# A change to a kernel

A Trainium2 kernel in raw Bass. Each change is traced through the code before it is run; then its result is given, and at the end why.

## The kernel

This version passes the check below. Lines that stand in the diff are not repeated here, as marked.

~~~python
import concourse.bass as bass
from concourse import mybir
from contextlib import ExitStack
def cross_attention(nc, x_rows, x_cols, ctx_rows, ctx_cols, w_text, b_text, w_audio, w_audio_t, b_audio, b_audio_col,
                    w_out, b_out, g1, beta1, g2, beta2, g_out, beta_out, out):
    f32 = mybir.dt.float32
    f32r = mybir.dt.float32r
    ALU = mybir.AluOpType
    ACT = mybir.ActivationFunctionType
    AX = mybir.AxisListType
    P = 128
    BATCHES, _, ROWS_H = x_rows.shape
    H = w_out.shape[1]
    D = w_audio.shape[0]
    T = ROWS_H // H
    L = T * P
    KH = H // P
    KD = D // P
    assert T == 4 and KH == 4 and L == 512
    SCALE = float(H) ** -0.5
    EPS = 1e-5
    DMA = 16
    def done(b, per_batch, i):
        return b * per_batch + (i + 1)
    ctx = ExitStack()
    with ctx:
        def sb(name, shape, dt=f32):
            return ctx.enter_context(nc.sbuf_tensor(name, shape, dt))
        def sem(name):
            return ctx.enter_context(nc.semaphore(name))
        wt_hi, wt_lo = sb("wt_hi", [P, KH, H], f32r), sb("wt_lo", [P, KH, H], f32r)
        wa_hi, wa_lo = sb("wa_hi", [P, KD, H], f32r), sb("wa_lo", [P, KD, H], f32r)
        wv_hi, wv_lo = sb("wv_hi", [P, KD, H], f32r), sb("wv_lo", [P, KD, H], f32r)
        bt_row, ba_row = sb("bt_row", [P, H]), sb("ba_row", [P, H])
        res_row = sb("res_row", [P, H])
        go_row, be_row = sb("go_row", [P, H]), sb("be_row", [P, H])
        cols = sb("cols", [P, 5, KH])
        G1, BETA1, G2, BETA2, BA = range(5)
        ident = sb("ident", [P, P])
        consts = sb("consts", [P, 4, T])
        MINUS_HALF, INV_H, EPSILON, ZERO = (consts[:, i, :] for i in range(4))
        w_mean = sb("w_mean", [P, KH + KD + 2])
        xT_in, cT_in = sb("xT_in", [P, KH, L]), sb("cT_in", [P, KD, L])
        c_in = sb("c_in", [P, T, D])
        y = sb("y", [P, T, H])
        xT_hi, xT_lo = sb("xT_hi", [P, KH, L], f32r), sb("xT_lo", [P, KH, L], f32r)
        cT_hi, cT_lo = sb("cT_hi", [P, KD, L], f32r), sb("cT_lo", [P, KD, L], f32r)
        c_hi, c_lo = sb("c_hi", [P, T, D], f32r), sb("c_lo", [P, T, D], f32r)
        q_rows, k_rows = sb("q_rows", [P, T, H]), sb("k_rows", [P, T, H])
        work = sb("work", [P, KH, L])
        squares_out = sb("squares_out", [P, 2, H], mybir.dt.bfloat16)
        qT_hi, qT_lo = sb("qT_hi", [P, KH, L], f32r), sb("qT_lo", [P, KH, L], f32r)
        kT_hi, kT_lo = sb("kT_hi", [P, KH, L], f32r), sb("kT_lo", [P, KH, L], f32r)
        pT_hi, pT_lo = sb("pT_hi", [P, T, L], f32r), sb("pT_lo", [P, T, L], f32r)
        pcT_hi, pcT_lo = sb("pcT_hi", [P, KD, L], f32r), sb("pcT_lo", [P, KD, L], f32r)
        q_sq, q_var, q_rstd = sb("q_sq", [P, T]), sb("q_var", [P, T]), sb("q_rstd", [P, T])
        k_sq, k_var, k_rstd = sb("k_sq", [P, T]), sb("k_var", [P, T]), sb("k_rstd", [P, T])
        s_max, s_bias = sb("s_max", [P, T]), sb("s_bias", [P, T])
        p_sum, p_inv = sb("p_sum", [P, T]), sb("p_inv", [P, T])
        y_bn, y_mv = sb("y_bn", [P, T, 6]), sb("y_mv", [P, T, 2])
        y_var, y_rstd = sb("y_var", [P, T]), sb("y_rstd", [P, T])
        y_mr, y_bias = sb("y_mr", [P, T]), sb("y_bias", [P, T])
        bank = [ctx.enter_context(nc.psum_tensor(f"bank{i}", [P, 512], f32)) for i in range(8)]
        A, B = bank[0:4], bank[4:8]
# ... lines 65 to 77 stand in the diff
        s_wvmm, s_resmm = sem("wv_product"), sem("res_product")
        s_wvhi, s_wvlo, s_res = sem("wv_hi_made"), sem("wv_lo_made"), sem("res_row_made")
        s_xTin, s_cTin, s_cin, s_xin = sem("xT_landed"), sem("cT_landed"), sem("c_landed"), sem("x_landed")
        s_xThi, s_xTlo = sem("xT_hi_made"), sem("xT_lo_made")
        s_cThi, s_cTlo = sem("cT_hi_made"), sem("cT_lo_made")
        s_chi, s_clo = sem("c_hi_made"), sem("c_lo_made")
        s_xres = sem("x_plus_res")
        s_tmm, s_tc, s_tsq, s_tvar, s_trs, s_qn = (
            sem("text_product"), sem("text_centred"), sem("text_squares"), sem("q_var_made"),
            sem("q_rstd_made"), sem("q_normed"))
        s_amm, s_ac, s_asq, s_avar, s_ars, s_kn = (
            sem("audio_product"), sem("audio_centred"), sem("audio_squares"), sem("k_var_made"),
            sem("k_rstd_made"), sem("k_normed"))
        s_qtr, s_qaff, s_qhi, s_qlo = sem("qT_in_psum"), sem("qT_affine"), sem("qT_hi_made"), sem("qT_lo_made")
        s_ktr, s_kaff, s_khi, s_klo = sem("kT_in_psum"), sem("kT_affine"), sem("kT_hi_made"), sem("kT_lo_made")
        s_smm, s_smax, s_sbias, s_exp = (
            sem("scores_product"), sem("scores_max"), sem("scores_bias"), sem("exp_made"))
        s_pinv = sem("p_inv_made")
        s_ptr, s_phi, s_plo = sem("pT_in_psum"), sem("pT_hi_made"), sem("pT_lo_made")
        s_pcmm, s_pchi, s_pclo = sem("p_ctx_product"), sem("pcT_hi_made"), sem("pcT_lo_made")
        s_omm, s_y, s_ybn, s_ymv = (
            sem("output_product"), sem("y_summed"), sem("y_bn_stats"), sem("y_mean_var"))
        s_yvar, s_yrs, s_ymr, s_ybias = sem("y_var_made"), sem("y_rstd_made"), sem("y_mr_made"), sem("y_bias_made")
        s_yn, s_yg, s_yout = sem("y_normed"), sem("y_scaled"), sem("y_finished")
        s_stored = sem("out_stored")
        block = ctx.enter_context(nc.Block())
        @block.sync
        def _(sp):
            def load_xT(b):
                sp.dma_start(xT_in[:, :, :], x_cols[b, :, :]
                             .rearrange("p (c l) -> p c l", c=KH)).then_inc(s_xTin, DMA)
            def load_cT(b):
                sp.dma_start(cT_in[:, :, :], ctx_cols[b, :, :]
                             .rearrange("p (c l) -> p c l", c=KD)).then_inc(s_cTin, DMA)
            def load_c(b):
                sp.dma_start(c_in[:, :, :], ctx_rows[b, :, :]
                             .rearrange("p (t d) -> p t d", t=T)).then_inc(s_cin, DMA)
# ... lines 115 to 125 stand in the diff
            sp.wait_ge(s_resmm, 1)
# ... lines 127 to 170 stand in the diff
            def transposes(src, c, psum, ready):
                for t in range(T):
                    last = nc.tensor.transpose(psum[:, t * P:(t + 1) * P], src[:, t, c * P:(c + 1) * P], ident[:, :])
                last.then_inc(ready, 1)
            def query_t(b, reused=True):
                pe.wait_ge(s_qn, done(b, T, T - 1))
                for c in range(KH):
                    if reused:
                        pe.wait_ge(s_plo, done(b - 1, T, c))
                    transposes(q_rows, c, A[c], s_qtr)
            def key_t(b):
                pe.wait_ge(s_kn, done(b, T, T - 1))
                for c in range(KH):
                    pe.wait_ge(s_qaff, done(b, KH, c))
# ... lines 185 to 193 stand in the diff
                    transposes(work, j, A[j], s_ptr)
            def probs_ctx(b, next1=True):
                pe.wait_ge(s_clo, done(b, 1, 0))
                pe.wait_ge(s_plo, done(b, T, T - 1))
                for i in range(KD):
                    if next1:
                        pe.wait_ge(s_ac, done(b + 1, T, i))
                    else:
                        pe.wait_ge(s_y, done(b - 1, T, T - 1))
                    d = slice(i * P, (i + 1) * P)
                    ch, cl = (lambda j: c_hi[:, j, d]), (lambda j: c_lo[:, j, d])
# ... lines 205 to 217 stand in the diff
                for k in range(KH):
# ... lines 219 to 232 stand in the diff
                scores(b)
                if next1:
                    text(b + 1, reused=not first)
                probs_t(b)
                if next1:
                    audio(b + 1)
                    query_t(b + 1)
                probs_ctx(b, next1)
                if next1:
                    key_t(b + 1)
                output(b)
            step(0, first=True)
            with pe.Fori(1, BATCHES - 1) as b:
                step(b)
# ... lines 247 to 268 stand in the diff
            def squares(b, centred, rows, sums, ready):
                for t in range(T):
                    if t >= 2:
                        act.wait_ge(ready, done(b, T, t - 2))
                    act.wait_ge(centred, done(b, T, t))
                    nc.scalar.activation(squares_out[:, t % 2, :], rows[:, t, :], ACT.Square,
                                         accum_out=sums[:, t:t + 1]).then_inc(ready, 1)
            def text_squares(b):
                squares(b, s_tc, q_rows, q_sq, s_tsq)
            def audio_squares(b):
                squares(b, s_ac, k_rows, k_sq, s_asq)
            def normed(b, rows, rstd, rstd_made, ready):
                act.wait_ge(rstd_made, done(b, 1, 0))
                for t in range(T):
                    nc.scalar.activation(rows[:, t, :], rows[:, t, :], ACT.Copy,
                                         scale=rstd[:, t:t + 1]).then_inc(ready, 1)
            def affine_t(b, in_psum, g, beta, ready, free=None):
                for c in range(KH):
                    if free is not None:
                        act.wait_ge(free, done(b, KH, c))
                    act.wait_ge(in_psum, done(b, KH, c))
                    nc.scalar.activation(work[:, c, :], A[c][:, :], ACT.Identity, scale=cols[:, g, c:c + 1],
                                         bias=cols[:, beta, c:c + 1]).then_inc(ready, 1)
            def exps(b):
                for t in range(T):
                    act.wait_ge(s_sbias, done(b, T, t))
                    nc.scalar.activation(work[:, t, :], A[t][:, :], ACT.Exp, scale=SCALE,
                                         bias=s_bias[:, t:t + 1],
                                         accum_out=p_sum[:, t:t + 1]).then_inc(s_exp, 1)
            def probs_hi(b):
                for j in range(T):
                    act.wait_ge(s_ptr, done(b, T, j))
                    nc.scalar.activation(pT_hi[:, j, :], A[j][:, :], ACT.Copy).then_inc(s_phi, 1)
            def probs_ctx_hi(b):
# ... lines 303 to 330 stand in the diff
                cut_c(b)
                exps(b)
                if next1:
                    text_squares(b + 1)
                probs_hi(b)
                if next1:
                    normed(b + 1, q_rows, q_rstd, s_trs, s_qn)
                    audio_squares(b + 1)
                    affine_t(b + 1, s_qtr, G1, BETA1, s_qaff)
                    normed(b + 1, k_rows, k_rstd, s_ars, s_kn)
                probs_ctx_hi(b)
                if next1:
# ... lines 343 to 349 stand in the diff
            step(BATCHES - 2, next2=False)
            step(BATCHES - 1, next1=False, next2=False)
        @block.vector
# ... lines 353 to 374 stand in the diff
                                        ALU.subtract).then_inc(s_clo, 1)
            def add_bias(b, product, rows, bias, ready):
                for t in range(T):
                    dve.wait_ge(product, done(b, T, t))
                    nc.vector.tensor_tensor(rows[:, t, :], B[t][:, :], bias[:, :], ALU.add).then_inc(ready, 1)
            def score_max(b, t):
                dve.wait_ge(s_smm, done(b, T, t))
                nc.vector.reduce_max(s_max[:, t:t + 1], A[t][:, :], AX.X).then_inc(s_smax, 1)
                dve.wait_ge(s_smax, done(b, T, t))
                nc.vector.tensor_scalar(s_bias[:, t:t + 1], s_max[:, t:t + 1], -SCALE, None,
                                        ALU.mult).then_inc(s_sbias, 1)
            def inverse_sums(b):
                dve.wait_ge(s_exp, done(b, T, T - 1))
                nc.vector.reciprocal(p_inv[:, :], p_sum[:, :]).then_inc(s_pinv, 1)
            def cut_transposed(b, made, hi_made, lo_made, hi, lo):
                for c in range(KH + 1):
                    if c < KH:
                        dve.wait_ge(made, done(b, KH, c))
                        nc.vector.tensor_copy(hi[:, c, :], work[:, c, :]).then_inc(hi_made, 1)
                    if c:
                        dve.wait_ge(hi_made, done(b, KH, c - 1))
                        nc.vector.tensor_tensor(lo[:, c - 1, :], work[:, c - 1, :], f(hi[:, c - 1, :]),
                                                ALU.subtract).then_inc(lo_made, 1)
            def probs_lo(b):
                for j in range(T):
                    dve.wait_ge(s_phi, done(b, T, j))
                    nc.vector.tensor_tensor(pT_lo[:, j, :], A[j][:, :], f(pT_hi[:, j, :]),
                                            ALU.subtract).then_inc(s_plo, 1)
            def probs_ctx_lo(b):
                for i in range(KD):
# ... lines 405 to 411 stand in the diff
                    dve.wait_ge(s_omm, done(b, T, t))
                    nc.vector.scalar_tensor_tensor(out=y[:, t, :], in0=B[t][:, :], scalar=p_inv[:, t:t + 1],
                                                   in1=y[:, t, :], op0=ALU.mult, op1=ALU.add).then_inc(s_y, 1)
                    dve.wait_ge(s_y, done(b, T, t))
                    nc.vector.bn_stats(y_bn[:, t, :], y[:, t, :]).then_inc(s_ybn, 1)
# ... lines 417 to 452 stand in the diff
                    cut_cT(b + 1)
                score_max(b, 1)
                cut_c(b)
                score_max(b, 2)
                score_max(b, 3)
                if next1:
                    add_bias(b + 1, s_tmm, q_rows, bt_row, s_tc)
                inverse_sums(b)
                probs_lo(b)
                if next1:
                    add_bias(b + 1, s_amm, k_rows, ba_row, s_ac)
                    cut_transposed(b + 1, s_qaff, s_qhi, s_qlo, qT_hi, qT_lo)
                probs_ctx_lo(b)
                if next1:
# ... lines 467 to 473 stand in the diff
            step(BATCHES - 2, next2=False)
            step(BATCHES - 1, next1=False, next2=False)
        @block.gpsimd
        def _(pool):
# ... lines 478 to 483 stand in the diff
            def inverse_deviation(b, sums, sums_made, var, var_made, rstd, rstd_made):
                pool.wait_ge(sums_made, done(b, T, T - 1))
                nc.gpsimd.tensor_tensor(var[:, :], sums[:, :], INV_H, ALU.mult).then_inc(var_made, 1)
                pool.wait_ge(var_made, done(b, 2, 0))
                nc.gpsimd.tensor_tensor(var[:, :], var[:, :], EPSILON, ALU.add).then_inc(var_made, 1)
                pool.wait_ge(var_made, done(b, 2, 1))
                nc.gpsimd.tensor_tensor(rstd[:, :], var[:, :], MINUS_HALF, ALU.pow).then_inc(rstd_made, 1)
            def text_deviation(b):
                inverse_deviation(b, q_sq, s_tsq, q_var, s_tvar, q_rstd, s_trs)
            def audio_deviation(b):
                inverse_deviation(b, k_sq, s_asq, k_var, s_avar, k_rstd, s_ars)
            def add_residual(b):
                pool.wait_ge(s_xin, DMA * (b + 1))
# ... lines 497 to 516 stand in the diff
            pool.wait_ge(s_res, 1)
            def step(b, next1=True):
                if next1:
                    text_deviation(b + 1)
# ... lines 521 to 527 stand in the diff
            step(BATCHES - 1, next1=False)
def kernel(**inputs):
    import numpy as _np
    import concourse.bacc as _bacc
    from concourse import mybir as _mybir
    from concourse.bass_utils import run_bass_kernel_spmd as _run
    P = 128
    x = _np.asarray(inputs["x"])
    c = _np.asarray(inputs["ctx_768"])
    def rows(a):
        n, r, d = a.shape
        return a.reshape(n, P, (r // P) * d)
    def columns(a):
        n, r, d = a.shape
        return a.reshape(n, P, r // P, d // P, P).transpose(0, 4, 3, 2, 1).reshape(n, P, (d // P) * r)
    def column(v):
        return v.reshape(-1, P).T
    w = {k.removeprefix("L0_xattn_"): _np.asarray(v) for k, v in inputs.items()}
    given = {
        "x_rows": rows(x), "x_cols": columns(x), "ctx_rows": rows(c), "ctx_cols": columns(c),
        "w_text": w["W_text"], "b_text": w["b_text"], "w_audio": w["W_audio"], "w_audio_t": w["W_audio"].T,
        "b_audio": w["b_audio"], "w_out": w["W_out"], "b_out": w["b_out"],
        "g1": column(w["g1"]), "beta1": column(w["beta1"]), "g2": column(w["g2"]), "beta2": column(w["beta2"]),
        "b_audio_col": column(w["b_audio"]), "g_out": w["g_out"], "beta_out": w["beta_out"],
    }
    nc = _bacc.Bacc("TRN2", target_bir_lowering=False, num_devices=1)
    arrays, aps = {}, {}
    for name, a in given.items():
        a = _np.ascontiguousarray(a)
        arrays[f"in_{name}"] = a
        aps[name] = nc.dram_tensor(f"in_{name}", a.shape, _mybir.dt.from_np(a.dtype), kind="ExternalInput").ap()
    n, r, d = x.shape
    aps["out"] = nc.dram_tensor("out_rows", (n, P, (r // P) * d), _mybir.dt.float32, kind="ExternalOutput").ap()
    cross_attention(nc, **aps)
    res = _run(nc, [arrays], core_ids=[0])
    return res.results[0]["out_rows"].reshape(n, r, d)
~~~

## The check

Each version is built for the chip and then run in the instruction-level simulator with its race detector on. The run must end, and the outputs must be finite and agree with the reference within bounds. A version can fail by a data race, a semaphore race, a deadlock, NaN or inf, wrong values, a read of memory that it has not written, or a refusal by the build. The simulator fills memory that was never written with NaN and refuses most reads of bytes that still belong to an earlier tile.

## Change 1, to the kernel above

~~~diff
--- before.py
+++ after.py
@@ -65,13 +65,17 @@
         wt_in, wa_in = q_rows, k_rows[:, 0:KD, :]
         wo_in, waT_in = work[:, :, :], c_in[:, :, :]
         ba_cols = y[:, :, 0:P]
-        s_wt, s_wa, s_wo, s_waT = sem("wt_landed"), sem("wa_landed"), sem("wo_landed"), sem("waT_landed")
-        s_rows = sem("rows_landed")
+        s_wt = [sem(f"wt_landed{c}") for c in range(KH)]
+        s_wa = [sem(f"wa_landed{c}") for c in range(KD)]
+        s_xT0 = [sem(f"xT_of_batch0_landed{c}") for c in range(KH)]
+        s_cT0 = [sem(f"cT_of_batch0_landed{c}") for c in range(KD)]
+        s_wo, s_waT = sem("wo_landed"), sem("waT_landed")
+        s_brows, s_rows = sem("projection_bias_rows_landed"), sem("output_rows_landed")
         s_cols = sem("cols_landed")
         s_const = sem("constants_made")
         s_ident0 = sem("identity_cleared")
         s_wmean = sem("weight_means")
-        s_wcent = sem("weights_centred")
+        s_bcent = sem("bias_rows_centred")
         s_wthi, s_wtlo = sem("wt_hi_made"), sem("wt_lo_made")
         s_wahi, s_walo = sem("wa_hi_made"), sem("wa_lo_made")
         s_bacols = sem("ba_cols_made")
@@ -115,11 +119,15 @@
             def load_x(b):
                 sp.dma_start(y[:, :, :], x_rows[b, :, :]
                              .rearrange("p (t h) -> p t h", t=T)).then_inc(s_xin, DMA)
-            load_xT(0)
-            load_cT(0)
-            sp.wait_ge(s_xTlo, 1)
+            for inp, src, w, w_src, landed, w_landed, chunks in (
+                    (xT_in, x_cols, wt_in, w_text, s_xT0, s_wt, KH),
+                    (cT_in, ctx_cols, wa_in, w_audio, s_cT0, s_wa, KD)):
+                for c in range(chunks):
+                    sp.dma_start(w[:, c, :], w_src[c * P:(c + 1) * P, :]).then_inc(w_landed[c], DMA)
+                    sp.dma_start(inp[:, c, :], src[0, :, c * L:(c + 1) * L]).then_inc(landed[c], DMA)
+            sp.wait_ge(s_xTlo, KH)
             load_xT(1)
-            sp.wait_ge(s_cTlo, 1)
+            sp.wait_ge(s_cTlo, KD)
             load_cT(1)
             sp.wait_ge(s_wvmm, KD)
             load_c(0)
@@ -127,44 +135,66 @@
             load_x(0)
             def step(b, next1=True, next2=True):
                 if next2:
-                    sp.wait_ge(s_xTlo, done(b + 1, 1, 0))
+                    sp.wait_ge(s_xTlo, done(b + 1, KH, KH - 1))
                     load_xT(b + 2)
-                    sp.wait_ge(s_cTlo, done(b + 1, 1, 0))
+                    sp.wait_ge(s_cTlo, done(b + 1, KD, KD - 1))
                     load_cT(b + 2)
                 if next1:
                     sp.wait_ge(s_clo, done(b, 1, 0))
                     load_c(b + 1)
+                if not next1:
+                    for t in range(T):
+                        sp.wait_ge(s_yout, done(b, T, t))
+                        sp.dma_start(out[b, :, t * H:(t + 1) * H], y[:, t, :]).then_inc(s_stored, DMA)
+                    return
                 sp.wait_ge(s_yout, done(b, T, T - 1))
                 sp.dma_start(out[b, :, :].rearrange("p (t h) -> p t h", t=T), y[:, :, :]).then_inc(s_stored, DMA)
-                if next1:
-                    sp.wait_ge(s_stored, DMA * (b + 1))
-                    load_x(b + 1)
+                sp.wait_ge(s_stored, DMA * (b + 1))
+                load_x(b + 1)
             step(0)
             with sp.Fori(1, BATCHES - 2) as b:
                 step(b)
             step(BATCHES - 2, next2=False)
             step(BATCHES - 1, next1=False, next2=False)
-            sp.wait_ge(s_stored, DMA * BATCHES)
+            sp.wait_ge(s_stored, DMA * (BATCHES - 1 + T))
         @block.tensor
         def _(pe):
-            def product(psum, pairs, chunks):
-                steps = [(l, r, k) for l, r in pairs for k in range(chunks)]
-                for n, (l, r, k) in enumerate(steps):
-                    last = nc.tensor.matmul(psum, l(k), r(k), start=(n == 0), stop=(n == len(steps) - 1))
+            def product(psum, pairs, chunks, before_chunk=lambda k: None):
+                for k in range(chunks):
+                    before_chunk(k)
+                    for n, (l, r) in enumerate(pairs):
+                        last = nc.tensor.matmul(psum, l(k), r(k), start=(k == 0 and n == 0),
+                                                stop=(k == chunks - 1 and n == len(pairs) - 1))
                 return last
-            def project(t, left_hi, left_lo, right_hi, right_lo, chunks, psum):
+            def halves(t, left_hi, left_lo, right_hi, right_lo):
                 rows = slice(t * P, (t + 1) * P)
                 lh, ll = (lambda k: left_hi[:, k, rows]), (lambda k: left_lo[:, k, rows])
                 rh, rl = (lambda k: right_hi[:, k, :]), (lambda k: right_lo[:, k, :])
-                return product(psum, [(lh, rh), (lh, rl), (ll, rh)], chunks)
+                return [(lh, rh), (lh, rl), (ll, rh)]
+            def project(t, left_hi, left_lo, right_hi, right_lo, chunks, psum, before_chunk=lambda k: None):
+                return product(psum, halves(t, left_hi, left_lo, right_hi, right_lo), chunks, before_chunk)
+            def project_as_cut(left_hi, left_lo, right_hi, right_lo, chunks, hi_made, lo_made, ready):
+                for k in range(chunks):
+                    for n in range(3):
+                        for made in (hi_made, lo_made)[min(n, 1)]:
+                            if n < 2:
+                                pe.wait_ge(made, k + 1)
+                        for t in range(T):
+                            l, r = halves(t, left_hi, left_lo, right_hi, right_lo)[n]
+                            last = nc.tensor.matmul(B[t][:, :], l(k), r(k), start=(k == 0 and n == 0),
+                                                    stop=(k == chunks - 1 and n == 2))
+                            if k == chunks - 1 and n == 2:
+                                last.then_inc(ready, 1)
             def text(b, reused=True):
-                pe.wait_ge(s_xTlo, done(b, 1, 0))
+                pe.wait_ge(s_xTlo, done(b, KH, KH - 1))
                 for t in range(T):
                     if reused:
                         pe.wait_ge(s_y, done(b - 2, T, t))
+                    elif t == 3:
+                        pe.wait_ge(s_res, 1)
                     project(t, xT_hi, xT_lo, wt_hi, wt_lo, KH, B[t][:, :]).then_inc(s_tmm, 1)
             def audio(b):
-                pe.wait_ge(s_cTlo, done(b, 1, 0))
+                pe.wait_ge(s_cTlo, done(b, KD, KD - 1))
                 for t in range(T):
                     pe.wait_ge(s_tc, done(b, T, t))
                     project(t, cT_hi, cT_lo, wa_hi, wa_lo, KD, B[t][:, :]).then_inc(s_amm, 1)
@@ -185,9 +215,11 @@
                     transposes(k_rows, c, A[c], s_ktr)
             def scores(b):
                 pe.wait_ge(s_qlo, done(b, KH, KH - 1))
-                pe.wait_ge(s_klo, done(b, KH, KH - 1))
-                for t in range(T):
-                    project(t, qT_hi, qT_lo, kT_hi, kT_lo, KH, A[t][:, :]).then_inc(s_smm, 1)
+                def key_chunk(k):
+                    pe.wait_ge(s_klo, done(b, KH, k))
+                for t in range(T):
+                    project(t, qT_hi, qT_lo, kT_hi, kT_lo, KH, A[t][:, :],
+                            key_chunk if t == 0 else lambda k: None).then_inc(s_smm, 1)
             def probs_t(b):
                 pe.wait_ge(s_exp, done(b, T, T - 1))
                 for j in range(T):
@@ -205,13 +237,15 @@
                     ph, pl = (lambda j: pT_hi[:, j, :]), (lambda j: pT_lo[:, j, :])
                     product(B[i][:, :], [(ch, ph), (cl, ph), (ch, pl)], T).then_inc(s_pcmm, 1)
             def output(b):
-                pe.wait_ge(s_pclo, done(b, KD, KD - 1))
-                for t in range(T):
-                    project(t, pcT_hi, pcT_lo, wv_hi, wv_lo, KD, B[t][:, :]).then_inc(s_omm, 1)
-            pe.wait_ge(s_wtlo, 1)
-            text(0, reused=False)
-            pe.wait_ge(s_walo, 1)
-            audio(0)
+                def chunk(k):
+                    pe.wait_ge(s_pclo, done(b, KD, k))
+                for t in range(T):
+                    project(t, pcT_hi, pcT_lo, wv_hi, wv_lo, KD, B[t][:, :],
+                            chunk if t == 0 else lambda k: None).then_inc(s_omm, 1)
+            project_as_cut(xT_hi, xT_lo, wt_hi, wt_lo, KH, (s_xThi, s_wthi), (s_xTlo, s_wtlo), s_tmm)
+            for t in range(T):
+                pe.wait_ge(s_tc, t + 1)
+            project_as_cut(cT_hi, cT_lo, wa_hi, wa_lo, KD, (s_cThi, s_wahi), (s_cTlo, s_walo), s_amm)
             pe.wait_ge(s_waT, DMA)
             pe.wait_ge(s_wo, DMA)
             for i in range(KD):
@@ -219,14 +253,14 @@
                     last = nc.tensor.matmul(A[i][:, :], waT_in[:, k, i * P:(i + 1) * P], wo_in[:, k, :],
                                             start=(k == 0), stop=(k == KH - 1))
                 last.then_inc(s_wvmm, 1)
+            pe.wait_ge(s_ac, T)
             pe.wait_ge(s_bacols, 1)
             for k in range(KH):
-                last = nc.tensor.matmul(A[3][:, :], ba_cols[:, k, 0:P], wo_in[:, k, :],
+                last = nc.tensor.matmul(B[3][:, :], ba_cols[:, k, 0:P], wo_in[:, k, :],
                                         start=(k == 0), stop=(k == KH - 1))
             last.then_inc(s_resmm, 1)
             pe.wait_ge(s_const, 5)
             pe.wait_ge(s_wvlo, KD)
-            pe.wait_ge(s_res, 1)
             query_t(0, reused=False)
             key_t(0)
             def step(b, first=False, next1=True):
@@ -247,22 +281,21 @@
             step(BATCHES - 1, next1=False)
         @block.scalar
         def _(act):
-            act.dma_start(wt_in[:, :, :], w_text.rearrange("(c p) h -> p c h", p=P)).then_inc(s_wt, DMA)
-            for row, v in ((bt_row, b_text), (ba_row, b_audio)):
-                act.dma_start(row[:, :], v.rearrange("(a h) -> a h", a=1).partition_broadcast(P)).then_inc(s_rows, DMA)
-            act.dma_start(wa_in, w_audio.rearrange("(c p) h -> p c h", p=P)).then_inc(s_wa, DMA)
-            for i, v in enumerate((g1, beta1, g2, beta2, b_audio_col)):
-                act.dma_start(cols[:, i, :], v).then_inc(s_cols, DMA)
-            act.dma_start(waT_in, w_audio_t.rearrange("(c p) d -> p c d", p=P)).then_inc(s_waT, DMA)
-            act.dma_start(wo_in[:, :, :], w_out.rearrange("(c p) h -> p c h", p=P)).then_inc(s_wo, DMA)
-            for row, v in ((res_row, b_out), (go_row, g_out), (be_row, beta_out)):
-                act.dma_start(row[:, :], v.rearrange("(a h) -> a h", a=1).partition_broadcast(P)).then_inc(s_rows, DMA)
             def cut_xT(b):
-                act.wait_ge(s_xTin, DMA * (b + 1))
-                nc.scalar.activation(xT_hi[:, :, :], xT_in[:, :, :], ACT.Copy).then_inc(s_xThi, 1)
+                act.wait_ge(s_xTin, DMA * b)
+                for c in range(KH):
+                    nc.scalar.activation(xT_hi[:, c, :], xT_in[:, c, :], ACT.Copy).then_inc(s_xThi, 1)
             def cut_cT(b):
-                act.wait_ge(s_cTin, DMA * (b + 1))
-                nc.scalar.activation(cT_hi[:, :, :], cT_in[:, :, :], ACT.Copy).then_inc(s_cThi, 1)
+                act.wait_ge(s_cTin, DMA * b)
+                for c in range(KD):
+                    nc.scalar.activation(cT_hi[:, c, :], cT_in[:, c, :], ACT.Copy).then_inc(s_cThi, 1)
+            def first_hi(inp, hi, w, w_hi, w_col, landed, hi_made, w_hi_made, chunks):
+                for c in range(chunks):
+                    act.wait_ge(landed[c], DMA)
+                    nc.scalar.activation(hi[:, c, :], inp[:, c, :], ACT.Copy).then_inc(hi_made, 1)
+                    act.wait_ge(s_wmean, 2 * (w_col + c) + 2)
+                    nc.scalar.activation(w_hi[:, c, :], w[:, c, :], ACT.Identity,
+                                         bias=w_mean[:, w_col + c:w_col + c + 1]).then_inc(w_hi_made, 1)
             def cut_c(b):
                 act.wait_ge(s_cin, DMA * (b + 1))
                 nc.scalar.activation(c_hi[:, :, :], c_in[:, :, :], ACT.Copy).then_inc(s_chi, 1)
@@ -303,28 +336,25 @@
                 for i in range(KD):
                     act.wait_ge(s_pcmm, done(b, KD, i))
                     nc.scalar.activation(pcT_hi[:, i, :], B[i][:, :], ACT.Copy).then_inc(s_pchi, 1)
-            def norm_y(b):
-                act.wait_ge(s_ybias, done(b, 1, 0))
-                for t in range(T):
+            def norm_y(b, by_tile=False):
+                for t in range(T):
+                    if by_tile or t == 0:
+                        act.wait_ge(s_ybias, done(b, 1, t))
                     nc.scalar.activation(y[:, t, :], y[:, t, :], ACT.Identity, scale=y_rstd[:, t:t + 1],
                                          bias=y_bias[:, t:t + 1]).then_inc(s_yn, 1)
-            cut_xT(0)
-            cut_cT(0)
-            act.wait_ge(s_wcent, KH)
-            nc.scalar.activation(wt_hi[:, :, :], wt_in[:, :, :], ACT.Copy).then_inc(s_wthi, 1)
-            act.wait_ge(s_wcent, KH + KD)
-            nc.scalar.activation(wa_hi[:, :, :], wa_in, ACT.Copy).then_inc(s_wahi, 1)
-            for i in range(KD):
-                act.wait_ge(s_wvmm, i + 1)
-                nc.scalar.activation(wv_hi[:, i, :], A[i][:, :], ACT.Copy).then_inc(s_wvhi, 1)
+            first_hi(xT_in, xT_hi, wt_in, wt_hi, 0, s_xT0, s_xThi, s_wthi, KH)
+            first_hi(cT_in, cT_hi, wa_in, wa_hi, KH + 2, s_cT0, s_cThi, s_wahi, KD)
             text_squares(0)
             normed(0, q_rows, q_rstd, s_trs, s_qn)
             audio_squares(0)
             normed(0, k_rows, k_rstd, s_ars, s_kn)
+            cut_xT(1)
+            for i in range(KD):
+                act.wait_ge(s_wvmm, i + 1)
+                nc.scalar.activation(wv_hi[:, i, :], A[i][:, :], ACT.Copy).then_inc(s_wvhi, 1)
             act.wait_ge(s_cols, 5 * DMA)
             affine_t(0, s_qtr, G1, BETA1, s_qaff)
             affine_t(0, s_ktr, G2, BETA2, s_kaff, s_qlo)
-            cut_xT(1)
             def step(b, next1=True, next2=True):
                 if next1:
                     cut_cT(b + 1)
@@ -343,7 +373,7 @@
                     affine_t(b + 1, s_ktr, G2, BETA2, s_kaff, s_qlo)
                 if next2:
                     cut_xT(b + 2)
-                norm_y(b)
+                norm_y(b, by_tile=not next1)
             step(0)
             with act.Fori(1, BATCHES - 2) as b:
                 step(b)
@@ -353,22 +383,38 @@
         def _(dve):
             def f(ap):
                 return ap.bitcast(f32)
-            def centre(w, c, col, landed, landed_at):
+            def row_mean(row, col, landed, landed_at):
                 dve.wait_ge(landed, landed_at)
-                nc.vector.reduce_sum(w_mean[:, col:col + 1], w, AX.X).then_inc(s_wmean, 1)
+                nc.vector.reduce_sum(w_mean[:, col:col + 1], row, AX.X).then_inc(s_wmean, 1)
                 dve.wait_ge(s_wmean, 2 * col + 1)
                 nc.vector.tensor_scalar(w_mean[:, col:col + 1], w_mean[:, col:col + 1], -1.0 / H, None,
                                         ALU.mult).then_inc(s_wmean, 1)
+            def first_lo(inp, hi, lo, w, w_hi, w_lo, w_col, w_landed, hi_made, lo_made, w_hi_made, w_lo_made, chunks):
+                for c in range(chunks):
+                    col = w_col + c
+                    row_mean(w[:, c, :], col, w_landed[c], DMA)
+                    dve.wait_ge(hi_made, c + 1)
+                    nc.vector.tensor_tensor(lo[:, c, :], inp[:, c, :], f(hi[:, c, :]),
+                                            ALU.subtract).then_inc(lo_made, 1)
+                    dve.wait_ge(w_hi_made, c + 1)
+                    nc.vector.scalar_tensor_tensor(out=w_lo[:, c, :], in0=w[:, c, :], scalar=w_mean[:, col:col + 1],
+                                                   in1=f(w_hi[:, c, :]), op0=ALU.add,
+                                                   op1=ALU.subtract).then_inc(w_lo_made, 1)
+            def centre_row(row, col):
+                row_mean(row[:, :], col, s_brows, 2 * DMA)
                 dve.wait_ge(s_wmean, 2 * col + 2)
-                nc.vector.tensor_scalar(w, w, w_mean[:, col:col + 1], None, ALU.add).then_inc(s_wcent, 1)
+                nc.vector.tensor_scalar(row[:, :], row[:, :], w_mean[:, col:col + 1], None,
+                                        ALU.add).then_inc(s_bcent, 1)
             def cut_xT(b):
-                dve.wait_ge(s_xThi, done(b, 1, 0))
-                nc.vector.tensor_tensor(xT_lo[:, :, :], xT_in[:, :, :], f(xT_hi[:, :, :]),
-                                        ALU.subtract).then_inc(s_xTlo, 1)
+                for c in range(KH):
+                    dve.wait_ge(s_xThi, done(b, KH, c))
+                    nc.vector.tensor_tensor(xT_lo[:, c, :], xT_in[:, c, :], f(xT_hi[:, c, :]),
+                                            ALU.subtract).then_inc(s_xTlo, 1)
             def cut_cT(b):
-                dve.wait_ge(s_cThi, done(b, 1, 0))
-                nc.vector.tensor_tensor(cT_lo[:, :, :], cT_in[:, :, :], f(cT_hi[:, :, :]),
-                                        ALU.subtract).then_inc(s_cTlo, 1)
+                for c in range(KD):
+                    dve.wait_ge(s_cThi, done(b, KD, c))
+                    nc.vector.tensor_tensor(cT_lo[:, c, :], cT_in[:, c, :], f(cT_hi[:, c, :]),
+                                            ALU.subtract).then_inc(s_cTlo, 1)
             def cut_c(b):
                 dve.wait_ge(s_chi, done(b, 1, 0))
                 nc.vector.tensor_tensor(c_lo[:, :, :], c_in[:, :, :], f(c_hi[:, :, :]),
@@ -405,7 +451,12 @@
                     dve.wait_ge(s_pchi, done(b, KD, i))
                     nc.vector.tensor_tensor(pcT_lo[:, i, :], B[i][:, :], f(pcT_hi[:, i, :]),
                                             ALU.subtract).then_inc(s_pclo, 1)
-            def output_rows(b):
+            def scale_and_shift(b, t):
+                dve.wait_ge(s_yn, done(b, T, t))
+                nc.vector.tensor_tensor(y[:, t, :], y[:, t, :], go_row[:, :], ALU.mult).then_inc(s_yg, 1)
+                dve.wait_ge(s_yg, done(b, T, t))
+                nc.vector.tensor_tensor(y[:, t, :], y[:, t, :], be_row[:, :], ALU.add).then_inc(s_yout, 1)
+            def output_rows(b, last=False):
                 dve.wait_ge(s_xres, done(b, 1, 0))
                 dve.wait_ge(s_pinv, done(b, 1, 0))
                 for t in range(T):
@@ -417,36 +468,32 @@
                     dve.wait_ge(s_walo, 1)
                     dve.wait_ge(s_ybn, done(b, T, t))
                     nc.vector.bn_aggr(y_mv[:, t, :], y_bn[:, t, :]).then_inc(s_ymv, 1)
-            for c in range(KH):
-                centre(wt_in[:, c, :], c, c, s_wt, DMA)
-            dve.wait_ge(s_wthi, 1)
-            nc.vector.tensor_tensor(wt_lo[:, :, :], wt_in[:, :, :], f(wt_hi[:, :, :]),
-                                    ALU.subtract).then_inc(s_wtlo, 1)
-            cut_xT(0)
-            for c in range(KD):
-                centre(wa_in[:, c, :], c, KH + c, s_wa, DMA)
-            centre(bt_row[:, :], 0, KH + KD, s_rows, 5 * DMA)
-            centre(ba_row[:, :], 0, KH + KD + 1, s_rows, 5 * DMA)
-            dve.wait_ge(s_wahi, 1)
-            nc.vector.tensor_tensor(wa_lo[:, :, :], wa_in, f(wa_hi[:, :, :]), ALU.subtract).then_inc(s_walo, 1)
-            cut_cT(0)
+                    if last and t:
+                        scale_and_shift(b, t - 1)
+                if last:
+                    scale_and_shift(b, T - 1)
+            first_lo(xT_in, xT_hi, xT_lo, wt_in, wt_hi, wt_lo, 0, s_wt, s_xThi, s_xTlo, s_wthi, s_wtlo, KH)
+            centre_row(bt_row, KH)
+            centre_row(ba_row, KH + 1)
+            first_lo(cT_in, cT_hi, cT_lo, wa_in, wa_hi, wa_lo, KH + 2, s_wa, s_cThi, s_cTlo, s_wahi, s_walo, KD)
+            dve.wait_ge(s_bcent, 2)
+            dve.wait_ge(s_wtlo, KH)
+            add_bias(0, s_tmm, q_rows, bt_row, s_tc)
             dve.wait_ge(s_cols, 5 * DMA)
             nc.vector.tensor_copy(ba_cols, cols[:, BA, :].rearrange("p (c o) -> p c o", o=1)
                                   .broadcast_to([P, KH, P])).then_inc(s_bacols, 1)
-            dve.wait_ge(s_wcent, KH + KD + 2)
-            dve.wait_ge(s_wtlo, 1)
-            add_bias(0, s_tmm, q_rows, bt_row, s_tc)
-            dve.wait_ge(s_walo, 1)
+            dve.wait_ge(s_walo, KD)
             add_bias(0, s_amm, k_rows, ba_row, s_ac)
+            cut_xT(1)
             for i in range(KD):
                 dve.wait_ge(s_wvhi, i + 1)
                 nc.vector.tensor_tensor(wv_lo[:, i, :], A[i][:, :], f(wv_hi[:, i, :]),
                                         ALU.subtract).then_inc(s_wvlo, 1)
+            dve.wait_ge(s_rows, 3 * DMA)
             dve.wait_ge(s_resmm, 1)
-            nc.vector.tensor_tensor(res_row[:, :], A[3][:, :], res_row[:, :], ALU.add).then_inc(s_res, 1)
+            nc.vector.tensor_tensor(res_row[:, :], B[3][:, :], res_row[:, :], ALU.add).then_inc(s_res, 1)
             cut_transposed(0, s_qaff, s_qhi, s_qlo, qT_hi, qT_lo)
             cut_transposed(0, s_kaff, s_khi, s_klo, kT_hi, kT_lo)
-            cut_xT(1)
             def step(b, next1=True, next2=True):
                 score_max(b, 0)
                 if next1:
@@ -467,7 +514,7 @@
                     cut_transposed(b + 1, s_kaff, s_khi, s_klo, kT_hi, kT_lo)
                 if next2:
                     cut_xT(b + 2)
-                output_rows(b)
+                output_rows(b, last=not next1)
             step(0)
             with dve.Fori(1, BATCHES - 2) as b:
                 step(b)
@@ -478,6 +525,14 @@
             nc.gpsimd.memset(ident[:, :], 0.0).then_inc(s_ident0, 1)
             for const, value in ((MINUS_HALF, -0.5), (INV_H, 1.0 / H), (EPSILON, EPS), (ZERO, 0.0)):
                 nc.gpsimd.memset(const, value).then_inc(s_const, 1)
+            for row, v in ((bt_row, b_text), (ba_row, b_audio)):
+                pool.dma_start(row[:, :], v.rearrange("(a h) -> a h", a=1).partition_broadcast(P)).then_inc(s_brows, DMA)
+            pool.dma_start(waT_in, w_audio_t.rearrange("(c p) d -> p c d", p=P)).then_inc(s_waT, DMA)
+            pool.dma_start(wo_in[:, :, :], w_out.rearrange("(c p) h -> p c h", p=P)).then_inc(s_wo, DMA)
+            for i, v in enumerate((g1, beta1, g2, beta2, b_audio_col)):
+                pool.dma_start(cols[:, i, :], v).then_inc(s_cols, DMA)
+            for row, v in ((res_row, b_out), (go_row, g_out), (be_row, beta_out)):
+                pool.dma_start(row[:, :], v.rearrange("(a h) -> a h", a=1).partition_broadcast(P)).then_inc(s_rows, DMA)
             pool.wait_ge(s_ident0, 1)
             nc.gpsimd.affine_select(out=ident[:, :], in_=ident[:, :], compare_op=ALU.not_equal, fill=1.0,
                                     base=0, pattern=[[-1, P]], channel_multiplier=1).then_inc(s_const, 1)
@@ -497,20 +552,26 @@
                 nc.gpsimd.tensor_tensor(y[:, :, :], y[:, :, :],
                                         res_row[:, :].rearrange("p (o h) -> p o h", o=1)
                                         .broadcast_to([P, T, H]), ALU.add).then_inc(s_xres, 1)
+            def norms(b, n, t):
+                nc.gpsimd.tensor_tensor(y_var[:, t], y_mv[:, t, 1], consts[:, 2, t], ALU.add).then_inc(s_yvar, 1)
+                pool.wait_ge(s_yvar, done(b, 1, n))
+                nc.gpsimd.tensor_tensor(y_rstd[:, t], y_var[:, t], consts[:, 0, t], ALU.pow).then_inc(s_yrs, 1)
+                pool.wait_ge(s_yrs, done(b, 1, n))
+                nc.gpsimd.tensor_tensor(y_mr[:, t], y_mv[:, t, 0], y_rstd[:, t], ALU.mult).then_inc(s_ymr, 1)
+                pool.wait_ge(s_ymr, done(b, 1, n))
+                nc.gpsimd.tensor_tensor(y_bias[:, t], consts[:, 3, t], y_mr[:, t], ALU.subtract).then_inc(s_ybias, 1)
             def finish(b):
                 pool.wait_ge(s_ymv, done(b, T, T - 1))
-                nc.gpsimd.tensor_tensor(y_var[:, :], y_mv[:, :, 1], EPSILON, ALU.add).then_inc(s_yvar, 1)
-                pool.wait_ge(s_yvar, done(b, 1, 0))
-                nc.gpsimd.tensor_tensor(y_rstd[:, :], y_var[:, :], MINUS_HALF, ALU.pow).then_inc(s_yrs, 1)
-                pool.wait_ge(s_yrs, done(b, 1, 0))
-                nc.gpsimd.tensor_tensor(y_mr[:, :], y_mv[:, :, 0], y_rstd[:, :], ALU.mult).then_inc(s_ymr, 1)
-                pool.wait_ge(s_ymr, done(b, 1, 0))
-                nc.gpsimd.tensor_tensor(y_bias[:, :], ZERO, y_mr[:, :], ALU.subtract).then_inc(s_ybias, 1)
+                norms(b, 0, slice(0, T))
                 for t in range(T):
                     pool.wait_ge(s_yn, done(b, T, t))
                     nc.gpsimd.tensor_tensor(y[:, t, :], y[:, t, :], go_row[:, :], ALU.mult).then_inc(s_yg, 1)
                     pool.wait_ge(s_yg, done(b, T, t))
                     nc.gpsimd.tensor_tensor(y[:, t, :], y[:, t, :], be_row[:, :], ALU.add).then_inc(s_yout, 1)
+            def finish_last(b):
+                for t in range(T):
+                    pool.wait_ge(s_ymv, done(b, T, t))
+                    norms(b, t, slice(t, t + 1))
             pool.wait_ge(s_const, 5)
             text_deviation(0)
             audio_deviation(0)
@@ -521,7 +582,10 @@
                 add_residual(b)
                 if next1:
                     audio_deviation(b + 1)
-                finish(b)
+                if next1:
+                    finish(b)
+                else:
+                    finish_last(b)
             step(0)
             with pool.Fori(1, BATCHES - 1) as b:
                 step(b)
~~~

### Trace

1. Diff in order.
 - Semaphores: `s_wt`, `s_wa`, `s_xT0`, `s_cT0` become per-chunk lists. `s_brows` splits from `s_rows`, and `s_bcent` replaces `s_wcent`.
 - SP: chunked first loads of `q_rows`/`xT_in` and `k_rows`/`cT_in`; `s_xTlo`/`s_cTlo` count KH/KD per batch; last batch stored per tile.
 - PE: `product` is chunk-major; `project_as_cut` fills B; `text` gains an `s_res` wait; `scores` and `output` wait per chunk; res product moves from A[3] to B[3].
 - ACT: weight DMAs leave; `first_hi`, chunked cuts, earlier `cut_xT(1)`, `norm_y` by tile.
 - DVE: `row_mean`, `first_lo`, `centre_row`, reordered prologue, `scale_and_shift`.
 - Pool: issues the remaining DMAs; `norms`, `finish_last`.

2. Means. `w_mean` has KH+KD+2 = 9 columns: text 0..3, bias 4..5, audio 6..8. DVE runs them in that order, two increments each. Text c=0: the sum makes 1, the wait is `2*col+1` = 1, the scale makes 2, and ACT waits for `2*(0+0)+2` = 2. Bias rows end at 12. Audio c=0: the sum makes 13, its wait is 13, ACT waits for 14. The last is 18 on both sides. Counts agree.

3. Does DVE read `w_mean` as a scalar too soon in `first_lo`? It first waits `w_hi_made >= c+1`, and ACT raised that only after `s_wmean` reached 2*col+2. The scale has completed. ACT reads `w[:, c, :]` without its own DMA wait, but DVE's `row_mean` waited `w_landed[c]` before the increment ACT waits for. ACT takes `inp` after `landed[c]`; DVE takes it after `hi_made`.

4. Values: hi is w+`w_mean` rounded to f32r, lo is (w+`w_mean`)-hi. `in0` and `in1` are SBUF from partition 0 with a `[P,1]` scalar. The removed in-place centring has no remaining reader, as both cuts apply the mean themselves.

5. `project_as_cut`: n=0 waits both hi at k+1, n=1 both lo, n=2 reads lo of the left and hi of the right, both covered. Start is true only at k=0, n=0, once in each B[t]; four groups in four banks do not clear each other's bits. `ready` rises four times, at k=chunks-1, n=2. Between the two calls PE waits `s_tc` 1..4, so the B banks are read out before the audio product.

6. Overwritten staging. `add_bias(0, ... q_rows ...)` overwrites `wt_in`: `s_wtlo >= 4` covers ACT's and DVE's reads, since each lo follows its hi. `k_rows` likewise after `s_walo >= 3`. `bt_row` and `ba_row` are centred before `s_bcent >= 2`, having landed by `s_brows` = 32, its total.

7. Prologue cycle? DVE finishes both `first_lo` calls, needing ACT `first_hi` and loads only. Then `s_tmm` comes from PE, `s_tc` releases the audio product, `s_cols` comes from unblocked Pool DMAs, and `s_amm` yields `s_ac`. ACT's `normed(0, k_rows, ...)` needs Pool's `audio_deviation(0)`, ahead of Pool's `s_res` wait. ACT `cut_xT(1)` waits `s_xTin >= 16`; SP issues `load_xT(1)` after `s_xTlo >= 4`. Then `s_wvhi`, `s_wvlo`, `s_resmm`, `s_res` follow. No cycle.

8. Does early `cut_xT(1)` overwrite `xT_hi` under batch 0's matmuls? ACT reaches it after `k_rstd`, which depends on `s_ac` and so `s_amm`; matmuls complete in program order, and text precedes audio. DVE's copy of the cut follows `s_amm` = 4. Both safe.

9. Bank B[3] for the res product: PE waits `s_ac >= 4`, so `add_bias` has read it. DVE reads it after `s_resmm`; its next writer is `text(1)` at t=3, which waits `s_res`. B[0..2] are covered by the same `s_ac`. Removing `s_res` before `query_t(0)` exposes A[3], but A[3] is no longer touched in the prologue; A[0..2] need `s_wvlo >= 3`, still there.

10. `wo_in` is `work`: ACT's first write waits `s_qtr`, raised on PE after the res product. `waT_in` is `c_in`: `load_c(0)` waits `s_wvmm` = KD. `ba_cols` in `y`: `load_x(0)` waits `s_resmm`, and PE had waited `s_bacols`.

11. Rows: `s_rows` totals 48 and DVE waits 48. Pool reads `go_row`/`be_row` only after `s_res`, which follows that wait; DVE's new reads come later on DVE.

12. Steady counts. `cut_xT(b)` waits DMA*b: batch 1 is the first `s_xTin` increment, 16; batch 2 is 32. SP step 0 waits `s_xTlo` at done(1,4,3) = 8, after `cut_xT(1)`; `s_cTlo` at done(1,3,2) = 6, after step 0's `cut_cT(1)`. Step b waits 4b+8. Last uses: step BATCHES-2 has no next2. `text(b)` waits 4b+4.

13. `scores`: t=0, k=0 writes A[0] once `s_klo` has chunk 0. ACT read A[0] for that chunk before. A[1] starts only after t=0 has passed all four waits. `kT_hi` chunk k precedes `kT_lo` chunk k. Closed for later t too.

14. `output`: t=0, k=0 writes B[0] after `s_pclo` chunk 0, following both readers of B[0]. B[1], B[2] come after chunk 2's wait. B[3]: was the audio bias add finished? With next1, `key_t(b+1)` waits `s_kn`, which depends on all of `s_ac`; in the last batch `probs_ctx` waits `s_y` of the preceding batch at T-1.

15. Last batch, b = N-1. `s_ybias` stands at b. `norms(b, n, ...)` raises it to b+n+1, and ACT waits `done(b,1,t)` = b+t+1. DVE t=1 publishes `s_ymv` for tile 1, then waits `s_yn` of tile 0, which needs Pool and ACT on tile 0 only, already published. t=3 is finished after the loop. Constants indices 2, 0, 3 are EPSILON, MINUS_HALF, ZERO. Writes to `y_bias[:, t]` and reads of t-1 touch different bytes.

16. `s_yg` and `s_yout` now have Pool increments, then DVE increments. Can they mix? Pool's last `s_yout` of b-1 gates the store, `load_x(b)`, `add_residual`, `s_xres`, which DVE waits for. Each `s_yg` step precedes its `s_yout`. Ordered.

17. Stores: N-1 whole ones plus four, and the final wait is DMA*(N-1+4). Earlier waits DMA*(b+1) each see one store in flight. Semaphores number about 87 of the 256 on the core, of which some are reserved.

18. Weighing: no fault was found. The riskiest new access is the res product in B[3], closed by `pe.wait_ge(s_ac, T)` and, for the next writer, `elif t == 3: pe.wait_ge(s_res, 1)`; second is the handover of `s_yg`, closed by `s_xres`. The forecast is a pass.

Verdict before the run: it passes the check (chance of passing: 88 in 100).

### Result

The version passed the check.

## Why change 1 passed

A near version deadlocked:

~~~text
DeadlockException: Deadlock detected!
simulate(): machine quiescent with 32 timeline(s) still parked — deadlock:
  core 0 I-1124: parked on SemWait { wait: SyncWait { sync_type: semaphore, id: 121, ant_name: Some("weight_means"), wait_mode: sem_ge_imm, wait_value: Some(10), wait_reg: None }, receive_overhead_ns: 8 }
  core 0 I-1566: parked on SemWait { wait: SyncWait { sync_type: semaphore, id: 121, ant_name: Some("weight_means"), wait_mode: sem_ge_imm, wait_value: Some(15), wait_reg: None }, receive_overhead_ns: 7 }
[cut]
~~~

From that version to this one (the hunks that bear on the fault; 3 others are left out):

~~~diff
--- before.py
+++ after.py
@@ -343,5 +344,5 @@
                                          bias=y_bias[:, t:t + 1]).then_inc(s_yn, 1)
             first_hi(xT_in, xT_hi, wt_in, wt_hi, 0, s_xT0, s_xThi, s_wthi, KH)
-            first_hi(cT_in, cT_hi, wa_in, wa_hi, KH, s_cT0, s_cThi, s_wahi, KD)
+            first_hi(cT_in, cT_hi, wa_in, wa_hi, KH + 2, s_cT0, s_cThi, s_wahi, KD)
             text_squares(0)
             normed(0, q_rows, q_rstd, s_trs, s_qn)
@@ -473,7 +474,7 @@
                     scale_and_shift(b, T - 1)
             first_lo(xT_in, xT_hi, xT_lo, wt_in, wt_hi, wt_lo, 0, s_wt, s_xThi, s_xTlo, s_wthi, s_wtlo, KH)
-            centre_row(bt_row, KH + KD)
-            centre_row(ba_row, KH + KD + 1)
-            first_lo(cT_in, cT_hi, cT_lo, wa_in, wa_hi, wa_lo, KH, s_wa, s_cThi, s_cTlo, s_wahi, s_walo, KD)
+            centre_row(bt_row, KH)
+            centre_row(ba_row, KH + 1)
+            first_lo(cT_in, cT_hi, cT_lo, wa_in, wa_hi, wa_lo, KH + 2, s_wa, s_cThi, s_cTlo, s_wahi, s_walo, KD)
             dve.wait_ge(s_bcent, 2)
             dve.wait_ge(s_wtlo, KH)
~~~

`s_wmean` is one counter shared by nine columns, and both engines turn a column number into a threshold: `dve.wait_ge(s_wmean, 2 * col + 1)` on DVE, `act.wait_ge(s_wmean, 2 * (w_col + c) + 2)` on ACT. That works only if column numbers rise in the order DVE runs them.

Here the order is text 0 to 3, bias rows 4 and 5, audio 6 to 8. After text the counter is 8. `centre_row(bt_row, KH)` sums to 9 and waits for 9. The audio calls pass `KH + 2` on both engines, so ACT first waits for 14, which DVE reaches.

The near version ran the bias rows second but gave them columns `KH + KD` and `KH + KD + 1`. DVE raised the counter to 9 and then waited for 2*7+1 = 15. ACT, with `w_col` = KH, waited for 2*4+2 = 10. Only DVE increments `s_wmean`, so neither wait can end. The message shows exactly these two, wait values 15 and 10 on `weight_means`. The rule comes from the code, and the message confirms the numbers.

The trace in hindsight. The forecast was right. Step 2 decided it: it ran the column order with counter values 1, 2, 12, 13, 14 and 18, the property whose loss parked the near version. Its closing forecast named the B[3] handover as riskiest instead, which the near run's message does not bear on. One clause is too wide: step 9 says that A[3] is no longer touched in the prologue, but `query_t(0, reused=False)` writes A[3] at c = 3. What holds is that nothing touches A[3] before that call, so dropping the `s_res` wait is safe. Step 2 took KD = 3 although D is not printed; the parked value 15 = 2*(4+KD)+1 confirms it. The pass settles step 7's question of a prologue cycle and, for the simulator's race detector, steps 9 and 16. The chip was not run.

To carry over. When one semaphore's thresholds are computed from an index, and a change reorders the calls or renumbers the indices, run the producer in its program order and check that each index's threshold equals the count reached there, on every waiting engine.
